# A change to a kernel

A Trainium2 kernel in raw Bass. Each change is traced through the code before it is run; then its result is given, and at the end why.

## The inputs

The reference program's inputs, by name, type and shape:

~~~text
x: float32 [16, 112, 256]
ctx_1024: float32 [16, 375, 256]
fside_BxSxS2_0: float32 [16, 112, 375]
mask_BxSxS2_ik1: int32 [16, 112, 375]
g_xattn: float32 [1]
g_ffn: float32 [1]
L0_xattn_wq_k: float32 [256, 256]
L0_xattn_wq_b: float32 [256]
L0_xattn_wk_k: float32 [256, 256]
L0_xattn_wk_b: float32 [256]
L0_xattn_wv_k: float32 [256, 256]
L0_xattn_wv_b: float32 [256]
L0_xattn_wo_k: float32 [256, 256]
L0_xattn_wo_b: float32 [256]
L0_ffn_norm_weight: float32 [256]
L0_ffn_router_w: float32 [8, 256]
L0_ffn_sw1: float32 [256, 1024]
L0_ffn_sb1: float32 [1024]
L0_ffn_sw2: float32 [1024, 256]
L0_ffn_sb2: float32 [256]
L0_ffn_ew1: float32 [8, 256, 1024]
L0_ffn_eb1: float32 [8, 1024]
L0_ffn_ew2: float32 [8, 1024, 256]
L0_ffn_eb2: float32 [8, 256]
~~~

## The kernel

This version passes the check below. Parts that the changes do not touch are left out, as marked.

~~~python
from contextlib import ExitStack
import concourse.bass as bass
from concourse import mybir
F32, F16, I32 = mybir.dt.float32, mybir.dt.float16, mybir.dt.int32
ALU = mybir.AluOpType
ACT = mybir.ActivationFunctionType
AX = mybir.AxisListType
P = 128
B, S, D = 16, 112, 256
S2, H = 375, 16
DH = D // H
T = B * S
NT = T // P
NTP = 8
KC = 3
KP = S2 // KC
ND = D // P
E, F = 8, 1024
NF = F // P
TILE = 256
ST = T // TILE
RT = (2 * T + E * (TILE - 1)) // TILE
ZT = -(-(RT + 2) // (B - 2))
ROWS = ZT * (B - 2) * TILE
assert ROWS >= (RT + 2) * TILE
RW = 2 * D + 4
YPAD = 4
YROWS = YPAD + 2 * T
SMALLS = 9
ZEROS = B - 2
QB = 4
QC = B // QB
Q_TILES = [range(-(-c * QB * S // P), -(-(c + 1) * QB * S // P)) for c in range(QC)]
W_ORDER = (1, 0, 2, 3)
HI, LO = 0, 1
PASSES = ((HI, HI), (HI, LO), (LO, HI))
ORDER = [h + d for h in range(0, H, 4) for d in (0, 2, 1, 3)]
SLOT = 64
STACK = 3 * DH
Q_PARTS, K_PARTS = (HI, LO, HI), (HI, HI, LO)
BACK = 2
LN_EPS, RMS_EPS = 1e-5, 1e-8
BIG = 3.0e38
def flamingo_block(nc, x, ctx, gp, mask, g_xattn, g_ffn, wq, bq, wk, bk, wv, bv, wo, bo, nw, router,
# ... lines 45 to 47 left out
    k_scratch = nc.dram_tensor("k_scratch", (B, H, STACK, S2), F16, kind="Internal").ap()
    q_scratch = nc.dram_tensor("q_scratch", (H, STACK, T), F16, kind="Internal").ap()
    x_sent = nc.dram_tensor("x_sent", (ROWS, RW), F16, kind="Internal").ap()
    y_back = nc.dram_tensor("y_back", (YROWS, D), F32, kind="Internal").ap()
    with ExitStack() as st:
        def sb(name, shape, dt):
            return st.enter_context(nc.sbuf_tensor(name, shape, dt))
        def sem(name):
            return st.enter_context(nc.semaphore(name))
# ... lines 57 to 65 left out
        q_stack = arena[:, :].bitcast(F16).rearrange("p (j t) -> p j t", j=H // 2)
        hid32 = arena[:, 0:NF * TILE].rearrange("p (f n) -> p f n", f=NF)
        hid = arena[:, NF * TILE:2 * NF * TILE].bitcast(F16).rearrange("p (a f n) -> p a f n", a=2, f=NF)
        back = arena[:, 0:NT * 2 * D].rearrange("p (i c d) -> p i c d", i=NT, c=2)
        xn2 = arena[:, 0:NT * D].rearrange("p (i d) -> p i d", i=NT)
# ... lines 71 to 111 left out
        before = sb("before", [P, 2, NTP + NT, E], F32)
# ... lines 113 to 115 left out
        est_i = sb("est_i", [P, 2, E], I32)
        tile_of = sb("tile_of", [P, E + 2], I32)
        token_row = sb("token_row", [P, NT], I32)
        words = sb("words", [P, TILE // P, 2], F32)
        dest = sb("dest", [P, TILE // P], I32)
        slots = sb("slots", [P, 2, NT], I32)
        w1s = sb("w1s", [P, ND, F], F32)
# ... lines 123 to 127 left out
        PAD = 2 * DH
# ... lines 129 to 131 left out
        NX = 2 * ND * F // 2 // D
        xin = sb("xin", [P, TILE // P, RW], F16)
        xT = sb("xT", [P, 2 * ND, TILE], F16)
        y_sb = sb("y_sb", [P, TILE // P, D], F32)
        zero = y_sb[:, :, :].rearrange("p a d -> p (a d)").bitcast(F16)
        ps = st.enter_context(nc.psum_tensor("ps", [P, 8, 512], F32))
        SC, PT, OB, PR = (0, 1), (2, 3), (4, 5), (6, 7)
        in_x, in_w = [sem(f"in_x{n}") for n in range(2)], [sem(f"in_wa{n}") for n in range(4)]
        in_small, in_bias = sem("in_small"), sem("in_bias")
        in_ctx = [sem(f"in_ctx{p}") for p in range(2)]
        in_mask = [sem(f"in_mask{p}") for p in range(2)]
        in_gp = [sem(f"in_gp{p}") for p in range(2)]
        consts = sem("consts")
        dve_step, act_step = sem("dve_step"), sem("act_step")
        dve_ask, act_ask, act_gave = sem("dve_ask"), sem("act_ask"), sem("act_gave")
# ... lines 147 to 170 left out
        w1_hi, w1_lo, w2_hi, w2_lo = sem("w1_hi"), sem("w1_lo"), sem("w2_hi"), sem("w2_lo")
        x_in = sem("x_in")
        xT_mm, xT_made = sem("xT_mm"), sem("xT_made")
        h_mm, h_relu, h_hi, h_split = sem("h_mm"), sem("h_relu"), sem("h_hi"), sem("h_split")
        y_mm, y_made, y_out, y_free = sem("y_mm"), sem("y_made"), sem("y_out"), sem("y_free")
        words_taken, word_made, dest_cmp = sem("words_taken"), sem("word_made"), sem("dest_cmp")
        back_in = [sem(f"back_in{n}") for n in range(NT // BACK)]
        mixed, out_done = sem("mixed"), sem("out_done")
        block = st.enter_context(nc.Block())
        SC_FREE, PROBS_FREE, PT_FREE, AT_FREE, O_FREE, Y_FREE = 2, 4, 2, 2, 2, 1
        def bank(n, rows, cols):
            return ps[0:rows, n, 0:cols]
        def turned_ctx(k):
            return ps[:, PR[k], 0:KC * P].bitcast(F16).rearrange("p (a c n) -> p a c n", a=2, c=KC)
        def turned_sums(p):
            return ps[:, OB[p], 256:256 + ND * S].rearrange("p (c q) -> p c q", c=ND)
        @block.sync
        def _(sp):
            half = NT // 2
            w_of = (wq, wk, wv, wo)
            def load_x(n):
                rows = slice(n * half * P, (n + 1) * half * P)
                sp.dma_start(x_sb[:, n * half:(n + 1) * half], x_rows[rows].rearrange("(i p) d -> p i d", p=P)).then_inc(in_x[n], 16)
            def load_attention_weights(n):
                sp.dma_start(wstage[:, n], w_of[n].rearrange("(c p) n -> p c n", p=P)).then_inc(in_w[n], 16)
            def load_context(b, p):
                sp.dma_start(ctx_in[:, p], ctx[bass.ds(b, 1)].rearrange("a (c p) d -> p (a c) d", p=KP)).then_inc(in_ctx[p], 16)
            def load_sides(b, p):
                sp.dma_start(mask_in[:, p], mask[bass.ds(b, 1)].rearrange("a q k -> q (a k)")).then_inc(in_mask[p], 16)
                sp.dma_start(gp_in[:, p], gp[bass.ds(b, 1)].rearrange("a q k -> q (a k)")).then_inc(in_gp[p], 16)
            load_x(0)
            load_context(0, 0)
            load_attention_weights(W_ORDER[0])
            load_x(1)
            for to, of in ((bcol_in[0:2, :], bq), (bcol_in[2:4, :], bk)):
                sp.dma_start(to, of.rearrange("(c p) -> c p", p=P)).then_inc(in_bias, 16)
            load_attention_weights(W_ORDER[1])
            load_sides(0, 0)
            load_attention_weights(W_ORDER[2])
            load_attention_weights(W_ORDER[3])
            smalls = [(bv_in[:, :], bv.rearrange("(a n) -> a n", a=1)),
                      (bo_bc[:, :], bo.partition_broadcast(P)),
                      (nw_bc[:, :], nw.partition_broadcast(P)),
                      (b1_in[0:E], eb1), (b1_in[E:E + 1], sb1.rearrange("(a n) -> a n", a=1)),
                      (r_in[:, :], router),
                      (gates[:, 0:1], g_xattn.partition_broadcast(P)),
                      (gates[:, 1:2], g_ffn.partition_broadcast(P)),
                      (sb2_bc[:, :], sb2.partition_broadcast(P))]
            for to, of in smalls:
                sp.dma_start(to, of).then_inc(in_small, 16)
            load_context(1, 1)
            load_sides(1, 1)
            def restack_keys(b, p):
                for m in range(ND):
                    high, low = sp.compute_val(7 * b + 3 + m), sp.compute_val(2 * b + 1 + m)
                    sp.wait_ge(in_x[0], 16)
                    sp.wait_ge(prep_act, high)
                    sp.wait_ge(prep_lo, low)
                    heads = k_scratch[bass.ds(b, 1), m * H // ND:(m + 1) * H // ND].rearrange("a h r k -> (a h) r k")
                    for n, c in enumerate(K_PARTS):
                        sp.dma_start(heads[:, n * DH:(n + 1) * DH], kT[:, c, m]).then_inc(k_out, 16)
                    sp.wait_ge(k_out, 96 * b + 48 * m + 48)
                    for par in range(2):
                        lo, pairs = par * SLOT, slice(m * H // 2 // ND, (m + 1) * H // 2 // ND)
                        sp.dma_start(kst[lo:lo + STACK, p, pairs], heads.rearrange("(j e) r k -> e r j k", e=2)[par]
                                     ).then_inc(k_in[p][m], 16)
            def load_weights(e):
                if e > 0:
                    sp.wait_ge(w1_lo, e + 1)
                sp.dma_start(w1s[:, :, :], ew1[e].rearrange("(c p) f -> p c f", p=P)).then_inc(in_w1, 16)
                if e > 0:
                    sp.wait_ge(w2_lo, e + 1)
                sp.dma_start(w2s[:, :, :], ew2[e].rearrange("(c p) d -> p c d", p=P)).then_inc(in_w2, 16)
            restack_keys(0, 0)
            sp.wait_ge(gap_zero, 1)
            def restack_queries(c):
                cols = slice(c * QB * S, (c + 1) * QB * S)
                sp.wait_ge(q_hi, ND * (c + 1))
                sp.wait_ge(q_lo, ND * (c + 1))
                for m in range(ND):
                    for n, a in enumerate(Q_PARTS):
                        sp.dma_start(q_scratch[m * H // ND:(m + 1) * H // ND, n * DH:(n + 1) * DH, cols], qT[:, a, m, cols]).then_inc(q_out, 16)
                sp.wait_ge(q_out, 96 * (c + 1))
                for par in range(2):
                    sp.dma_start(q_stack[par * SLOT:par * SLOT + STACK, :, cols],
                                 q_scratch[:, :, cols].rearrange("(j e) r t -> e r j t", e=2)[par]).then_inc(q_in[c], 16)
            restack_queries(0)
            sp.wait_ge(sent_zero, 1)
            def send_zeros(t):
                sp.dma_start(x_sent[bass.ds(t * ZT * TILE, ZT * TILE)].rearrange("(a p) c -> p a c", p=P),
                             zero[:, 0:RW].unsqueeze(1).to_broadcast([P, ZT * TILE // P, RW])).then_inc(z_done, 16)
            def step(t, p, more):
                if more:
                    turned, next_t = sp.compute_val(7 * t + 5), sp.compute_val(t + 1)
                    sp.wait_ge(in_x[0], 16)
                    sp.wait_ge(prep_mm, turned)
                    sp.wait_ge(ctx_lo, next_t)
                    sp.wait_ge(neg_made, next_t)
                    load_context(t + 2, p)
                    load_sides(t + 2, p)
                restack_keys(t + 1, 1 - p)
                if isinstance(t, int) and t + 1 < QC:
                    restack_queries(t + 1)
                if isinstance(t, int) and t + 1 == QC:
                    sp.wait_ge(small_T, 2)
                    sp.dma_start(w1s[:, :, :], sw1.rearrange("(c p) f -> p c f", p=P)).then_inc(in_w1, 16)
                    sp.wait_ge(w_lo, 4)
                    sp.dma_start(w2s[:, :, :], sw2.rearrange("(c p) d -> p c d", p=P)).then_inc(in_w2, 16)
                if more:
                    send_zeros(t)
            for t in range(QC + 1):
                step(t, t % 2, True)
            with sp.Fori(QC // 2, B // 2 - 2) as i:
                step(2 * i + 1, 1, True)
                step(2 * i + 2, 0, True)
            step(B - 3, 1, True)
            step(B - 2, 0, False)
            sp.wait_ge(w1_lo, 1)
            sp.wait_ge(w2_lo, 1)
            load_weights(0)
            sp.wait_ge(av_made, H // 2 * B + AT_FREE)
            sp.dma_start(b2_bc, eb2.partition_broadcast(P)).then_inc(in_b2, 16)
            def load_tile(r):
                sp.dma_start(xin[:, :, :], x_sent[bass.ds(r * TILE, TILE)].rearrange("(a p) c -> p a c", p=P)).then_inc(x_in, 16)
            load_weights(1)
            sp.wait_ge(scattered, 16 * 2 * NT)
            load_tile(0)
            sp.wait_ge(xT_mm, 1)
            sp.wait_ge(words_taken, 1)
            load_tile(1)
            sp.wait_ge(tiles_made, 1)
            for e in range(E):
                first = sp.value_load(tile_of[0:1, e:e + 1], min_val=e, max_val=RT)
                end = sp.value_load(tile_of[0:1, e + 1:e + 2], min_val=e + 1, max_val=RT)
                if e + 2 < E:
                    load_weights(e + 2)
                with sp.Fori(first, end) as r:
                    taken = sp.compute_val(r + 2)
                    sp.wait_ge(in_x[0], 16)
                    sp.wait_ge(xT_mm, taken)
                    sp.wait_ge(words_taken, taken)
                    load_tile(r + 2)
            done = sp.compute_val(end + Y_FREE)
            sp.wait_ge(in_x[0], 16)
            sp.wait_ge(y_free, done)
            for n in range(NT // BACK):
                sp.dma_start(back[:, n * BACK:(n + 1) * BACK].rearrange("p i c d -> p i (c d)"),
                             y_back[YPAD + n * BACK * 2 * P:YPAD + (n + 1) * BACK * 2 * P].rearrange("(i p c) d -> p i (c d)", p=P, c=2)
                             ).then_inc(back_in[n], 16)
            for n in range(NT // BACK):
                sp.wait_ge(mixed, (n + 1) * BACK)
                rows, tiles = slice(n * BACK * P, (n + 1) * BACK * P), slice(n * BACK, (n + 1) * BACK)
                sp.dma_start(out_rows[rows].rearrange("(i p) d -> p i d", p=P), x_sb[:, tiles]).then_inc(out_done, 16)
            sp.wait_ge(out_done, 16 * NT // BACK)
        @block.gpsimd
        def _(pool):
            pool.memset(ident[:, :], 0.0).then_inc(consts, 1)
            pool.wait_ge(consts, 1)
            pool.affine_select(out=ident[:, :], in_=ident[:, :], compare_op=ALU.not_equal, fill=1.0,
                               base=0, pattern=[[-1, P]], channel_multiplier=1).then_inc(consts, 1)
            pool.wait_ge(consts, 2)
            pool.tensor_copy(ident16[:, :], ident[:, :]).then_inc(consts, 1)
            pool.memset(ones16[:, :], 1.0).then_inc(consts, 1)
            pool.wait_ge(consts, 4)
            pool.memset(arena[32:64, :], 0.0).then_inc(gap_zero, 1)
            pool.wait_ge(gap_zero, 1)
            def make_neg(b, p, n):
                loaded = pool.compute_val(16 * n)
                pool.wait_ge(consts, 4)
                pool.wait_ge(in_mask[p], loaded)
                pool.tensor_scalar(neg[:, p], mask_in[:, p], 1.0e9, -1.0e9, ALU.mult, ALU.add).then_inc(neg_made, 1)
            def take_queries(b, p):
                rows = slice(0, SLOT + STACK)
                pool.tensor_copy(qb[rows, p], q_stack[rows, :, bass.ds(b * S, S)]).then_inc(qb_made, 1)
            def split_context(b, p, n, turned):
                loaded = pool.compute_val(16 * n)
                now = pool.compute_val(b + 1)
                pool.wait_ge(consts, 4)
                pool.wait_ge(in_ctx[p], loaded)
                if turned is not None:
                    pool.wait_ge(prep_mm, turned)
                pool.tensor_copy(ctx_pair[:, HI], ctx_in[:, p]).then_inc(ctx_hi, 1)
                pool.wait_ge(consts, 4)
                pool.wait_ge(ctx_hi, now)
                pool.tensor_tensor(ctx_pair[:, LO], ctx_in[:, p], ctx_pair[:, HI], ALU.subtract).then_inc(ctx_lo, 1)
            split_context(0, 0, 1, None)
            make_neg(0, 0, 1)
            for w in (w1, w2):
                pool.memset(w[:, 1].rearrange("p a n c -> p (a n c)").bitcast(F32), 0.0).then_inc(pad_zero, 1)
            split_context(1, 1, 1, ND)
            make_neg(1, 1, 1)
            pool.memset(zero, 0.0).then_inc(sent_zero, 1)
            pool.wait_ge(gap_zero, 1)
            pool.wait_ge(q_in[0], 32)
            take_queries(0, 0)
            take_queries(1, 1)
            pool.memset(tri[:, :], 0.0).then_inc(consts, 1)
            pool.wait_ge(consts, 5)
            pool.affine_select(out=tri[:, :], in_=tri[:, :], compare_op=ALU.is_ge, fill=1.0,
                               base=0, pattern=[[-1, P]], channel_multiplier=1).then_inc(consts, 1)
            for e in range(E):
                pool.memset(order[:, e:e + 1], float(E - e)).then_inc(sum_zero, 1)
            pool.memset(before[:, :, :, :], 0.0).then_inc(sum_zero, 1)
            pool.memset(est[:, :, :], 0.0).then_inc(sum_zero, 1)
            pool.iota(token_row[:, :], [[2 * P, NT]], base=YPAD, channel_multiplier=2).then_inc(sum_zero, 1)
            pool.wait_ge(sum_zero, E + 3)
            def step(t, p, n):
                turned = pool.compute_val(7 * t + 9)
                split_context(t + 2, p, n, turned)
                done = pool.compute_val(16 * t + 16 + SC_FREE)
                pool.wait_ge(consts, 4)
                pool.wait_ge(sc_read, done)
                make_neg(t + 2, p, n)
                take_queries(t + 2, p)
            for t in range(4):
                if t == 2:
                    pool.wait_ge(q_in[1], 32)
                step(t, t % 2, t // 2 + 2)
            for c in range(2, QC):
                pool.wait_ge(q_in[c], 32)
            with pool.Fori(2, B // 2 - 1) as i:
                step(2 * i, 0, i + 2)
                step(2 * i + 1, 1, i + 2)
            pool.wait_ge(in_w1, 16)
            pool.tensor_copy(w1[:, 0, HI], w1s[:, :, :]).then_inc(w1_hi, 1)
            pool.wait_ge(in_w2, 16)
            pool.tensor_copy(w2[:, 0, HI], w2s[:, :, :]).then_inc(w2_hi, 1)
            def split_low(n, p):
                pool.wait_ge(w1_hi, n + 1)
                pool.tensor_tensor(w1[:, p, LO], w1s[:, :, :], w1[:, p, HI], ALU.subtract).then_inc(w1_lo, 1)
                pool.wait_ge(w2_hi, n + 1)
                pool.tensor_tensor(w2[:, p, LO], w2s[:, :, :], w2[:, p, HI], ALU.subtract).then_inc(w2_lo, 1)
# ... lines 403 to 412 left out
            for i in range(NT):
                for j in range(2):
                    pool.indirect_dma_start(x_sent[:, :], bass.IndirectOffsetOnAxis(ap=slots[:, j, i:i + 1], axis=0),
                                            xpair[:, i], None).then_inc(scattered, 16)
            pool.wait_ge(tiles_made, 1)
            for e in range(E):
                first = pool.value_load(tile_of[0:1, e:e + 1], min_val=e, max_val=RT)
                end = pool.value_load(tile_of[0:1, e + 1:e + 2], min_val=e + 1, max_val=RT)
                if e + 1 < E:
                    split_low(e + 2, e % 2)
                with pool.Fori(first, end) as r:
                    made, gone = pool.compute_val(2 * r + 2 * ST + 4), pool.compute_val(32 * r + 32)
                    pool.wait_ge(consts, 4)
                    pool.wait_ge(y_made, made)
                    for a in range(TILE // P):
                        pool.indirect_dma_start(y_back[:, :], bass.IndirectOffsetOnAxis(ap=dest[:, a:a + 1], axis=0),
                                                y_sb[:, a], None).then_inc(y_out, 16)
                    pool.wait_ge(consts, 4)
                    pool.wait_ge(y_out, gone)
                    pool.sem_inc(y_free, 1)
        @block.scalar
        def _(act):
            def weights_high(n):
                act.wait_ge(in_w[n], 16)
                act.activation(wpair[:, n, HI], wstage[:, n], ACT.Copy, scale=0.25 if n == 0 else 1.0).then_inc(w_hi, 1)
            def turned_high(tiles):
                for i in tiles:
                    act.wait_ge(xn_T, i + 1)
                    act.activation(xnT[:, HI, :, i * P:(i + 1) * P], bank(i % 4, P, D).rearrange("p (c t) -> p c t", c=ND),
                                   ACT.Copy).then_inc(xn_hi, 1)
            def queries_high(c):
                for m in range(ND):
                    act.wait_ge(q_mm, ND * c + m + 1)
                    act.activation(qT[:, HI, m, c * QB * S:(c + 1) * QB * S], bank(OB[m], P, QB * S), ACT.Identity,
                                   bias=bcol[:, m:m + 1]).then_inc(q_hi, 1)
            def prep_piece(b, k, p):
# ... lines 449 to 460 left out
                    if isinstance(b, int) and b == 0:
                        act.wait_ge(pad_zero, 2)
                    act.activation(head_columns(p, 0, 2), bank(PR[1], KP, 2 * D).rearrange("p (c h d) -> p c h d", c=2, h=H),
                                   ACT.Copy).then_inc(prep_act, 1)
                else:
                    act.activation(head_columns(p, 2, 3), bank(PR[0], KP, D).rearrange("p (c h d) -> p c h d", c=1, h=H),
                                   ACT.Copy).then_inc(prep_act, 1)
            def head_columns(p, first, end):
                return values_pad[p][:, first:end, 0:H * PAD].rearrange("p c (h e) -> p c h e", h=H)[:, :, :, DH:PAD]
            def take_sums(t, p):
                act.wait_ge(rT_mm, t + 1)
                act.wait_ge(o_read, t + O_FREE)
                act.activation(rT[:, :, :], turned_sums(p), ACT.Copy).then_inc(rT_made, 1)
            def split_out(t):
                act.wait_ge(o_read, t + 1 + O_FREE)
                act.activation(oT[:, HI, :, bass.ds(t * S, S)], o32[:, :, :], ACT.Copy).then_inc(oT_hi, 1)
            weights_high(W_ORDER[0])
            act.wait_ge(small_T, 1)
            act.activation(bcol[:, 0:2], bank(PR[0], P, 4)[:, 0:2], ACT.Copy, scale=0.25).then_inc(small_out, 1)
            act.activation(bcol[:, 2:4], bank(PR[0], P, 4)[:, 2:4], ACT.Copy).then_inc(small_out, 1)
            weights_high(W_ORDER[1])
            act.wait_ge(dve_ask, 1)
            act.activation(nrm[:, 1], nrm[:, 0], ACT.Sqrt).then_inc(act_gave, 1)
            for k in range(4):
                prep_piece(0, k, 0)
            turned_high(Q_TILES[0])
            turned_high(Q_TILES[1])
            queries_high(0)
            weights_high(W_ORDER[2])
            weights_high(W_ORDER[3])
            act.wait_ge(in_small, 16 * SMALLS)
            act.activation(bv_pair[:, HI], bv_in[:, :], ACT.Copy).then_inc(w_hi, 1)
            for c in range(1, QC):
                if c + 1 < QC:
                    turned_high(Q_TILES[c + 1])
                queries_high(c)
            for k in range(4, 7):
                prep_piece(0, k, 0)
            act.wait_ge(small_T, 3)
            act.activation(b1[:, :, :], bank(PT[0], P, NF * (E + 1)).rearrange("p (f e) -> p f e", f=NF), ACT.Copy).then_inc(small_out, 1)
            act.activation(routerT[:, HI], bank(PT[1], P, ND * E).rearrange("p (c e) -> p c e", c=ND), ACT.Copy).then_inc(small_out, 1)
            act.activation(gates[:, :], gates[:, :], ACT.Tanh).then_inc(act_gave, 1)
            def step(t, p, first=False, prep=True):
                act.wait_ge(rr_made, t + 1)
                pieces = {2: 0, 3: 1, 6: 2, 8: 3, 11: 4, 14: 5}
                for n in range(H):
                    act.wait_ge(sc_read, 16 * t + n + 1 + SC_FREE)
                    act.activation(probs[:, n % 4], probs[:, n % 4], ACT.Exp, bias=negmax[:, p, n:n + 1], scale=-1.0,
                                   accum_out=rowsum[:, p, ORDER[n]:ORDER[n] + 1]).then_inc(exp_made, 1)
                    if n == 0 and not first:
                        prep_piece(t, 6, p)
                    if prep and n in pieces:
                        prep_piece(t + 1, pieces[n], 1 - p)
                    if n == 5 and not first:
                        take_sums(t - 1, 1 - p)
                    if n == 8 and not first:
                        split_out(t - 1)
            step(0, 0, first=True)
            with act.Fori(0, B // 2 - 1) as i:
                step(2 * i + 1, 1)
                step(2 * i + 2, 0)
            step(B - 1, 1, prep=False)
            take_sums(B - 1, 1)
            split_out(B - 1)
            act.wait_ge(dve_ask, 2)
            act.activation(nrm[:, 1], nrm[:, 0], ACT.Sqrt).then_inc(act_gave, 1)
            def turned(i):
                act.wait_ge(n2_T, i + 1)
                act.activation(x2T[:, :, :, i * P:(i + 1) * P].rearrange("p a c t -> p (a c) t"),
                               ps[:, i % 4, 0:D].bitcast(F16).rearrange("p (c t) -> p c t", t=P), ACT.Copy).then_inc(n2_Ts, 1)
            act.wait_ge(root_made, 1)
            for i in range(NT):
                act.wait_ge(n2_made, i + 1)
                act.activation(xpair[:, i, 0:D], xn2[:, i], ACT.Copy, scale=nrm[:, 2, i:i + 1]).then_inc(n2_hi, 1)
                if i >= 2:
                    turned(i - 2)
            turned(NT - 2)
            turned(NT - 1)
            def split_high(n, p):
                act.wait_ge(in_w1, 16 * n + 16)
                act.activation(w1[:, p, HI], w1s[:, :, :], ACT.Copy).then_inc(w1_hi, 1)
            def activate(i, e):
                for f in range(NF):
                    act.wait_ge(h_mm, NF * i + (f | 1) + 1)
                    act.activation(hid32[:, f], ps[:, f // 2 % 4, f % 2 * TILE:(f % 2 + 1) * TILE], ACT.Relu,
                                   bias=b1[:, f, e:e + 1]).then_inc(h_relu, 1)
            def take_tile(r):
                act.wait_ge(xT_mm, r + 1)
                act.activation(xT[:, :, :], ps[:, 6, 0:2 * TILE].bitcast(F16).rearrange("p (c t) -> p c t", c=2 * ND),
                               ACT.Copy).then_inc(xT_made, 1)
            activate(0, E)
            split_high(1, 1)
            with act.Fori(1, ST) as i:
                activate(i, E)
            take_tile(0)
            act.wait_ge(dve_ask, 3)
            act.activation(top[:, 6:8], top[:, 6:8], ACT.Exp, scale=-1.0).then_inc(act_gave, 1)
            act.wait_ge(tiles_made, 1)
            for e in range(E):
                first = act.value_load(tile_of[0:1, e:e + 1], min_val=e, max_val=RT)
                end = act.value_load(tile_of[0:1, e + 1:e + 2], min_val=e + 1, max_val=RT)
                if e + 1 < E:
                    split_high(e + 2, e % 2)
                with act.Fori(first, end) as r:
                    activate(r + ST, e)
                    take_tile(r + 1)
        @block.tensor
        def _(pe):
            pe.wait_ge(consts, 3)
            pe.wait_ge(in_bias, 32)
            pe.transpose(bank(PR[0], P, 4), bcol_in[:, :], ident[0:4, 0:4]).then_inc(small_T, 1)
            def turn_x(tiles):
                for i in tiles:
                    pe.wait_ge(xn_made, i + 1)
                    if i >= 4:
                        pe.wait_ge(xn_lo, i - 3)
                    for c in range(ND):
                        mm = pe.transpose(ps[:, i % 4, c * P:(c + 1) * P], xn[:, i % NX, c * P:(c + 1) * P], ident[:, :])
                    mm.then_inc(xn_T, 1)
            def queries(c):
                pe.wait_ge(w_lo, 2)
                pe.wait_ge(xn_hi, Q_TILES[c].stop)
                pe.wait_ge(xn_lo, Q_TILES[c].stop)
                for m in range(ND):
                    if c > 0:
                        pe.wait_ge(q_lo, ND * (c - 1) + m + 1)
                    parts = [(w, a, k) for k in range(ND) for w, a in PASSES]
                    for j, (w, a, k) in enumerate(parts):
                        mm = pe.matmul(bank(OB[m], P, QB * S), wpair[:, 0, w, k, m * P:(m + 1) * P],
                                       xnT[:, a, k, c * QB * S:(c + 1) * QB * S], start=(j == 0), stop=(j == len(parts) - 1))
                    mm.then_inc(q_mm, 1)
            def turn_ctx(b, k):
                if k == 0:
                    pe.wait_ge(ctx_lo, b + 1)
                    if isinstance(b, int) and b == 0:
                        pe.wait_ge(small_out, 2)
                    else:
                        pe.wait_ge(prep_act, 7 * b)
                for a in range(2):
                    for c in range(KC):
                        mm = pe.transpose(turned_ctx(k)[:, a, c, 0:KP], ctx_pair[:, a, c, k * P:(k + 1) * P], ident16[0:KP, 0:KP])
                mm.then_inc(prep_mm, 1)
            def keys(b, m, part):
                if part == 0:
                    pe.wait_ge(prep_act, 7 * b + 2)
                    if isinstance(b, int) and b == 0 and m == 0:
                        pe.wait_ge(w_lo, 1)
                for j, (w, a) in enumerate(PASSES):
                    mm = pe.matmul(bank(PR[m], P, S2), wpair[:, 1, w, part, m * P:(m + 1) * P], ctxT[:, a, part],
                                   start=(part == 0 and j == 0), stop=(part == 1 and j == 2))
                if part == 1:
                    mm.then_inc(prep_mm, 1)
            def turn_gp(b, p, n):
                pe.wait_ge(in_gp[p], 16 * n)
                pe.wait_ge(prep_lo, 2 * b + 1)
                for c in range(KC):
                    mm = pe.transpose(ps[0:KP, PR[0], c * S:(c + 1) * S], gp_in[:, p, c * KP:(c + 1) * KP], ident[0:S, 0:S])
                mm.then_inc(prep_mm, 1)
            def vals(b, c, part):
                if c == 0 and part == 0:
                    pe.wait_ge(prep_lo, 2 * b + 2)
                    if isinstance(b, int) and b == 0:
                        pe.wait_ge(w_lo, 5)
                        pe.wait_ge(consts, 4)
                if c == 2 and part == 0:
                    pe.wait_ge(prep_act, 7 * b + 5)
                to = ps[0:KP, PR[0] if c == 2 else PR[1], c % 2 * D:c % 2 * D + D]
                if part == 0:
                    for a in range(2):
                        pe.matmul(to, ones16[0:1, 0:KP], bv_pair[0:1, a], start=(a == 0), stop=False)
                for j, (a, w) in enumerate(PASSES):
                    mm = pe.matmul(to, ctxT[:, a, part, c * KP:(c + 1) * KP], wpair[:, 2, w, part], start=False, stop=(part == 1 and j == 2))
                if part == 1 and c > 0:
                    mm.then_inc(prep_mm, 1)
            def prep_slot(b, n, p, loads):
                if n < 2:
                    turn_ctx(b, n)
                elif 3 <= n < 7:
                    keys(b, (n - 3) // 2, (n - 3) % 2)
                elif n == 8:
                    turn_gp(b, p, loads)
                elif 9 <= n < 15:
                    vals(b, (n - 9) // 2, (n - 9) % 2)
            def turn_sums(t, p):
                pe.wait_ge(rr_made, t + 1 + O_FREE)
                for c in range(ND):
                    mm = pe.transpose(turned_sums(p)[:, c], rrow[:, c * H // ND:(c + 1) * H // ND].rearrange("q h d -> q (h d)"),
                                      ident[0:S, 0:S])
                mm.then_inc(rT_mm, 1)
            def scores(t, n, p, loaded=None):
                h = ORDER[n]
                if n % (H // ND) == 0:
                    pe.wait_ge(k_in[p][n // (H // ND)], loaded)
                if n == 0:
                    pe.wait_ge(qb_made, t + 1)
                pe.wait_ge(sc_read, 16 * t + n + 1)
                rows = slice(h % 2 * SLOT, h % 2 * SLOT + STACK)
                pe.matmul(bank(SC[n % 2], S, S2), qb[rows, p, h // 2], kst[rows, p, h // 2], start=True, stop=True).then_inc(sc_made, 1)
            def turn_probs(t, n):
                pe.wait_ge(exp_made, 16 * t + n + 1)
                pe.wait_ge(pt_read, 16 * t + n + 1)
                for c in range(KC):
                    mm = pe.transpose(ps[0:KP, PT[n % 2], c * S:(c + 1) * S], probs[:, n % 4, c * KP:(c + 1) * KP], ident[0:S, 0:S])
                mm.then_inc(pt_made, 1)
            def values(t, n, p):
# ... lines 666 to 669 left out
                for c in range(KC):
                    for k in (n, n + 1):
                        h = ORDER[k]
                        half, row = h // (H // ND), h % (H // ND) // 2 * PAD
                        first = h * PAD + (DH if h % 2 == 0 else 0)
                        mm = pe.matmul(ps[row:row + PAD, OB[p], half * S:(half + 1) * S], values_pad[p][:, c, first:first + PAD],
                                       probsT[:, k % 4, c], start=(h % 2 == 0 and c == 0), stop=(h % 2 == 1 and c == KC - 1))
                mm.then_inc(av_made, 1)
# ... lines 678 to 696 left out
            for n in range(4):
                scores(0, n, 0, 32)
            def step(t, p, loads, loaded, loaded_next, first=False, prep=True):
                for n in range(H):
                    turn_probs(t, n)
                    if n + 4 < H:
                        scores(t, n + 4, p, loaded)
                    elif prep:
                        scores(t + 1, n + 4 - H, 1 - p, loaded_next)
                    if n % 2 == 0:
                        if n > 0:
                            values(t, n - 2, p)
                        elif not first:
                            values(t - 1, H - 2, 1 - p)
                    if n == 3 and not first:
                        turn_sums(t - 1, 1 - p)
                    if prep:
                        prep_slot(t + 1, n, 1 - p, loads)
            pe.wait_ge(small_out, 4)
            pe.wait_ge(w_lo, 6)
            step(0, 0, 1, 32, 32, first=True)
            with pe.Fori(0, B // 2 - 1) as i:
                step(2 * i + 1, 1, i + 2, i * 32 + 32, i * 32 + 64)
                step(2 * i + 2, 0, i + 2, i * 32 + 64, i * 32 + 64)
# ... lines 721 to 733 left out
            def route(i):
                pe.wait_ge(n2_Ts, i + 1)
                parts = [(a, w, k) for k in range(ND) for a in range(2) for w in range(2)]
                for j, (a, w, k) in enumerate(parts):
                    mm = pe.matmul(ps[:, PR[1], P + i * E:P + (i + 1) * E], x2T[:, a, k, i * P:(i + 1) * P], routerT[:, w, k],
                                   start=(j == 0), stop=(j == len(parts) - 1))
                mm.then_inc(rl_mm, 1)
# ... lines 741 to 752 left out
            def turn_tile(r):
                pe.wait_ge(x_in, 16 * r + 16)
                for a in range(TILE // P):
                    for c in range(2 * ND):
                        mm = pe.transpose(ps[:, 6, 0:2 * TILE].bitcast(F16)[:, c * TILE + a * P:c * TILE + (a + 1) * P],
                                          xin[:, a, c * P:(c + 1) * P], ident16[:, :])
                mm.then_inc(xT_mm, 1)
            def hidden(p, rows):
                for f in range(NF):
                    parts = [(w, a, k) for k in range(ND) for w, a in PASSES]
                    for j, (w, a, k) in enumerate(parts):
                        mm = pe.matmul(ps[:, f // 2 % 4, f % 2 * TILE:(f % 2 + 1) * TILE], w1[:, p, w, k, f * P:(f + 1) * P],
                                       rows(a, k), start=(j == 0), stop=(j == len(parts) - 1))
                    mm.then_inc(h_mm, 1)
            def results(i, p):
                for a in range(TILE // P):
                    pe.wait_ge(y_made, 2 * i + a + 1)
                    for f in range(NF):
                        if a == 0 and f % 2 == 0:
                            pe.wait_ge(h_split, (NF // 2) * i + f // 2 + 1)
                        for j, (u, w) in enumerate(PASSES):
                            mm = pe.matmul(ps[:, 4 + a, 0:D], hid[:, u, f, a * P:(a + 1) * P], w2[:, p, w, f],
                                           start=(f == 0 and j == 0), stop=(f == NF - 1 and j == 2))
                    mm.then_inc(y_mm, 1)
            def shared_tile(i):
                hidden(0, lambda a, k: x2T[:, a, k, bass.ds(i * TILE, TILE)])
                if isinstance(i, int) and i == 0:
                    rank_pairs()
                if isinstance(i, int) and i == ST - 1:
                    turn_tile(0)
                results(i, 0)
            def rank_pairs():
                pe.wait_ge(consts, 6)
                pe.wait_ge(cnt_made, 1)
                rk = bank(PR[1], P, NT * E)
                pe.matmul(rk, tri[:, :], count16[:, 0].rearrange("p i e -> p (i e)"), start=True, stop=False)
                pe.matmul(rk, ones16[:, :], count16[:, 1].rearrange("p i e -> p (i e)"), start=False, stop=True).then_inc(rank_mm, 1)
                pe.matmul(ps[:, PR[1], NT * E:(NT + 1) * E], ones16[:, :], count16[:, 2, 0], start=True, stop=True).then_inc(rank_mm, 1)
            pe.wait_ge(w1_lo, 1)
            pe.wait_ge(w2_lo, 1)
            shared_tile(0)
            with pe.Fori(1, ST - 1) as i:
                shared_tile(i)
            shared_tile(ST - 1)
            pe.wait_ge(tiles_made, 1)
            for e in range(E):
                first = pe.value_load(tile_of[0:1, e:e + 1], min_val=e, max_val=RT)
                end = pe.value_load(tile_of[0:1, e + 1:e + 2], min_val=e + 1, max_val=RT)
                p = (e + 1) % 2
                pe.wait_ge(w1_lo, e + 2)
                pe.wait_ge(w2_lo, e + 2)
                with pe.Fori(first, end) as r:
                    pe.wait_ge(xT_made, r + 1)
                    hidden(p, lambda a, k: xT[:, a * ND + k])
# ... lines 807 to 809 left out
        def _(dve):
            steps = [0]
            def then(ins):
                steps[0] += 1
                ins.then_inc(dve_step, 1)
                dve.wait_ge(dve_step, steps[0])
            def inverse_root(gave):
                dve.wait_ge(act_gave, gave)
                then(dve.reciprocal(nrm[:, 3], nrm[:, 1]))
                then(dve.tensor_tensor(nrm[:, 3], nrm[:, 3], nrm[:, 0], ALU.mult))
                then(dve.tensor_tensor(nrm[:, 3], nrm[:, 3], nrm[:, 1], ALU.add))
                then(dve.tensor_scalar(nrm[:, 3], nrm[:, 3], 0.5, None, ALU.mult))
                then(dve.reciprocal(nrm[:, 2], nrm[:, 3]))
            for i in range(NT):
                if i % (NT // 2) == 0:
                    dve.wait_ge(in_x[i // (NT // 2)], 16)
                last = dve.bn_stats(stats[:, i], x_sb[:, i])
            then(last)
# ... lines 828 to 831 left out
            def weights_low(n):
                dve.wait_ge(w_hi, W_ORDER.index(n) + 1)
                if n == 0:
                    dve.scalar_tensor_tensor(wpair[:, 0, LO], wstage[:, 0], 0.25, wpair[:, 0, HI], ALU.mult, ALU.subtract).then_inc(w_lo, 1)
                else:
                    dve.tensor_tensor(wpair[:, n, LO], wstage[:, n], wpair[:, n, HI], ALU.subtract).then_inc(w_lo, 1)
            def norm_x(tiles):
                for i in tiles:
                    if i >= NX:
                        dve.wait_ge(xn_T, i - NX + 1)
                    dve.tensor_scalar(xn[:, i % NX], x_sb[:, i], mv[:, i, 0:1], nrm[:, 2, i:i + 1], ALU.subtract, ALU.mult).then_inc(xn_made, 1)
            def turned_low(tiles):
                for i in tiles:
                    dve.wait_ge(xn_hi, i + 1)
                    cols = slice(i * P, (i + 1) * P)
                    dve.tensor_tensor(xnT[:, LO, :, cols], bank(i % 4, P, D).rearrange("p (c t) -> p c t", c=ND),
                                      xnT[:, HI, :, cols], ALU.subtract).then_inc(xn_lo, 1)
            def queries_low(c):
                for m in range(ND):
                    dve.wait_ge(q_hi, ND * c + m + 1)
                    cols = slice(c * QB * S, (c + 1) * QB * S)
                    dve.scalar_tensor_tensor(qT[:, LO, m, cols], bank(OB[m], P, QB * S), bcol[:, m:m + 1], qT[:, HI, m, cols],
                                             ALU.add, ALU.subtract).then_inc(q_lo, 1)
            def keys_low(b, m):
                dve.wait_ge(prep_act, 7 * b + 3 + m)
                dve.scalar_tensor_tensor(kT[:, LO, m], bank(PR[m], P, S2), bcol[:, 2 + m:3 + m], kT[:, HI, m],
                                         ALU.add, ALU.subtract).then_inc(prep_lo, 1)
# ... lines 859 to 887 left out
            def mask_scores(t, n, p):
                if n == 0:
                    dve.wait_ge(neg_made, t + 1)
                head = dve.compute_val(16 * t + n + 1)
                dve.wait_ge(neg_made, 1)
                dve.wait_ge(sc_made, head)
                dve.wait_ge(pt_made, head)
                dve.tensor_tensor_reduce(probs[:, n % 4], bank(SC[n % 2], S, S2), neg[:, p], -1.0, BIG, ALU.add, ALU.min,
                                         negmax[:, p, n:n + 1]).then_inc(sc_read, 1)
            def weigh(t, n, p):
                dve.wait_ge(pt_made, 16 * t + n + 1 + PROBS_FREE)
                dve.wait_ge(av_made, 8 * t + n // 2 - 1 + AT_FREE)
                dve.tensor_tensor(probsT[:, n % 4], bank(PT[n % 2], KP, KC * S).rearrange("p (c q) -> p c q", c=KC),
                                  gpT[:, p], ALU.mult).then_inc(pt_read, 1)
            def invert_sums(t, p):
                dve.wait_ge(exp_made, 16 * t + 16)
                if not (isinstance(t, int) and t == 0):
                    dve.wait_ge(rT_mm, t)
                dve.reciprocal(rinv[:, :], rowsum[:, p]).then_inc(ri_made, 1)
                dve.wait_ge(ri_made, t + 1)
                dve.tensor_copy(rrow[:, :, :], rinv[:, :].unsqueeze(2).to_broadcast([S, H, DH])).then_inc(rr_made, 1)
            def divide(t, p):
                dve.wait_ge(av_made, 8 * t + 8 + AT_FREE)
                dve.wait_ge(rT_made, t + 1)
                dve.tensor_tensor(o32[:, :, :], bank(OB[p], P, ND * S).rearrange("p (c q) -> p c q", c=ND), rT[:, :, :],
                                  ALU.mult).then_inc(o_read, 1)
            def split_out(t):
                dve.wait_ge(oT_hi, t + 1)
                cols = bass.ds(t * S, S)
                dve.tensor_tensor(oT[:, LO, :, cols], o32[:, :, :], oT[:, HI, :, cols], ALU.subtract).then_inc(oT_lo, 1)
            for n in range(3):
                mask_scores(0, n, 0)
            def step(t, p, first=False, prep=True):
                for n in range(H):
                    if n + 3 < H:
# ... lines 923 to 926 left out
                    if prep and n in (5, 7):
                        keys_low(t + 1, (n - 5) // 2)
                    if n == 1 and not first:
                        invert_sums(t - 1, 1 - p)
                    if n == 6 and not first:
                        divide(t - 1, 1 - p)
                    if n == 9 and not first:
                        split_out(t - 1)
            step(0, 0, first=True)
            with dve.Fori(0, B // 2 - 1) as i:
                step(2 * i + 1, 1)
                step(2 * i + 2, 0)
# ... lines 939 to 957 left out
            def center(tiles):
                for i in tiles:
                    dve.scalar_tensor_tensor(xn2[:, i], x_sb[:, i], mv[:, i, 0:1], nw_bc[:, :], ALU.subtract, ALU.mult).then_inc(n2_made, 1)
# ... lines 961 to 971 left out
            def spread(col):
                return col.unsqueeze(2).to_broadcast([P, NT, E])
            def choose(src, n):
                then(dve.tensor_reduce(top[:, n], src, AX.X, ALU.max))
                then(dve.tensor_tensor(rt[:, 3], src, spread(top[:, n]), ALU.is_equal))
                then(dve.tensor_tensor(rt[:, 3], rt[:, 3], order[:, :].unsqueeze(1).to_broadcast([P, NT, E]), ALU.mult))
                then(dve.tensor_reduce(top[:, 2 + n], rt[:, 3], AX.X, ALU.max))
                then(dve.tensor_tensor(rt[:, n], rt[:, 3], spread(top[:, 2 + n]), ALU.is_equal))
            def running(buf, n, pad, steps):
                for k in range(steps):
                    src, to = buf(k % 2), buf((k + 1) % 2)
                    then(dve.tensor_tensor(to[:, pad:pad + n], src[:, pad:pad + n], src[:, pad - 2 ** k:pad - 2 ** k + n], ALU.add))
# ... lines 984 to 992 left out
            def place_pairs():
                dve.wait_ge(rank_mm, 2)
                then(dve.tensor_scalar(est_i[:, 0, :], ps[:, PR[1], NT * E:(NT + 1) * E], 1.0, float(TILE - 1), ALU.max, ALU.add))
                then(dve.tensor_scalar(est_i[:, 1, :], est_i[:, 0, :], TILE.bit_length() - 1, None, ALU.arith_shift_right))
                then(dve.tensor_copy(est[:, 0, E:2 * E], est_i[:, 1, :]))
                running(lambda k: est[:, k], E, E, 3)
                dve.tensor_copy(tile_of[:, 0:E + 1], est[:, 1, E - 1:2 * E]).then_inc(tiles_made, 1)
                then(dve.tensor_scalar(est[:, 4, 0:E], est[:, 1, E - 1:2 * E - 1], float(TILE), None, ALU.mult))
                then(dve.tensor_tensor(rt[:, 4], bank(PR[1], P, NT * E).rearrange("p (i e) -> p i e", e=E),
                                       est[:, 4, 0:E].unsqueeze(1).to_broadcast([P, NT, E]), ALU.add))
# ... lines 1003 to 1008 left out
            def split_hidden(i):
                for g in range(NF // 2):
                    two = slice(2 * g, 2 * g + 2)
                    dve.wait_ge(h_relu, NF * i + 2 * g + 2)
                    dve.tensor_copy(hid[:, HI, two], hid32[:, two]).then_inc(h_hi, 1)
                    dve.wait_ge(h_hi, (NF // 2) * i + g + 1)
                    dve.tensor_tensor(hid[:, LO, two], hid32[:, two], hid[:, HI, two], ALU.subtract).then_inc(h_split, 1)
            def split_high(n, p):
                dve.wait_ge(in_w2, 16 * n + 16)
                dve.tensor_copy(w2[:, p, HI], w2s[:, :, :]).then_inc(w2_hi, 1)
            def shared_tile(i):
                split_hidden(i)
                for a in range(TILE // P):
                    dve.wait_ge(y_mm, 2 * i + a + 1)
                    row = bass.ds(2 * i + a, 1)
                    dve.scalar_tensor_tensor(x_sb[:, row].rearrange("p a d -> p (a d)"), ps[:, 4 + a, 0:D], gates[:, 1:2],
                                             x_sb[:, row].rearrange("p a d -> p (a d)"), ALU.mult, ALU.add).then_inc(y_made, 1)
# ... lines 1026 to 1032 left out
            then(dve.tensor_tensor(x_sb[:, :, :], x_sb[:, :, :], sb2_bc[:, :].unsqueeze(1).to_broadcast([P, NT, D]), ALU.add))
            with dve.Fori(3, ST) as i:
                shared_tile(i)
            dve.wait_ge(act_gave, 4)
# ... lines 1037 to 1045 left out
            def take_words(r):
                dve.wait_ge(x_in, 16 * r + 16)
                dve.tensor_copy(words[:, :, :], xin[:, :, 2 * D:RW].bitcast(F32)).then_inc(words_taken, 1)
            take_words(0)
            dve.wait_ge(tiles_made, 1)
            for e in range(E):
                first = dve.value_load(tile_of[0:1, e:e + 1], min_val=e, max_val=RT)
                end = dve.value_load(tile_of[0:1, e + 1:e + 2], min_val=e + 1, max_val=RT)
                if e + 1 < E:
                    split_high(e + 2, e % 2)
                with dve.Fori(first, end) as r:
                    split_hidden(r + ST)
                    dve.wait_ge(words_taken, r + 1)
                    dve.wait_ge(y_free, r + Y_FREE)
                    dve.scalar_tensor_tensor(dest[:, :], words[:, :, 1], float(E - e), words[:, :, 0], ALU.not_equal, ALU.add).then_inc(dest_cmp, 1)
                    dve.wait_ge(dest_cmp, 2 * r + 1)
                    dve.tensor_scalar(dest[:, 1:2], dest[:, 1:2], 2.0, None, ALU.max).then_inc(dest_cmp, 1)
                    take_words(r + 1)
                    for a in range(TILE // P):
                        dve.wait_ge(y_mm, 2 * r + 2 * ST + a + 1)
                        dve.tensor_tensor(y_sb[:, a], ps[:, 4 + a, 0:D], b2_bc[:, e], ALU.add).then_inc(y_made, 1)
# ... lines 1067 to 1071 left out
_INS = ['x', 'ctx_1024', 'fside_BxSxS2_0', 'mask_BxSxS2_ik1', 'g_xattn', 'g_ffn', 'L0_xattn_wq_k', 'L0_xattn_wq_b',
# ... lines 1073 to 1075 left out
_OUTS = [((B, S, D), 'float32')]
def kernel(**inputs):
    import numpy as _np
    import concourse.bacc as _bacc
    from concourse import mybir as _mybir
    from concourse.bass_utils import run_bass_kernel_spmd as _run
    nc = _bacc.Bacc("TRN2", target_bir_lowering=False, num_devices=1)
    arrays, args = {}, []
    for name in _INS:
        a = _np.ascontiguousarray(inputs[name])
        arrays[f"in_{name}_dram"] = a
        args.append(nc.dram_tensor(f"in_{name}_dram", a.shape, _mybir.dt.from_np(a.dtype), kind="ExternalInput").ap())
    for i, (shape, dtype) in enumerate(_OUTS):
        dt = _mybir.dt.from_np(_np.dtype(dtype))
        args.append(nc.dram_tensor(f"out_{i}_dram", shape, dt, kind="ExternalOutput").ap())
# ... lines 1091 to 1095 left out
~~~

## The check

Each version is built for the chip and then run in the instruction-level simulator with its race detector on. The run must end, and the outputs must be finite and agree with the reference within bounds. A version can fail by a data race, a semaphore race, a deadlock, NaN or inf, wrong values, a read of memory that it has not written, or a refusal by the build. The simulator fills memory that was never written with NaN and refuses most reads of bytes that still belong to an earlier tile.

## Change 1, to the kernel above

~~~diff
--- before.py
+++ after.py
@@ -290,26 +290,13 @@
             load_weights(0)
             sp.wait_ge(av_made, H // 2 * B + AT_FREE)
             sp.dma_start(b2_bc, eb2.partition_broadcast(P)).then_inc(in_b2, 16)
-            def load_tile(r):
-                sp.dma_start(xin[:, :, :], x_sent[bass.ds(r * TILE, TILE)].rearrange("(a p) c -> p a c", p=P)).then_inc(x_in, 16)
             load_weights(1)
             sp.wait_ge(scattered, 16 * 2 * NT)
-            load_tile(0)
-            sp.wait_ge(xT_mm, 1)
-            sp.wait_ge(words_taken, 1)
-            load_tile(1)
+            sp.dma_start(xin[:, :, :], x_sent[0:TILE].rearrange("(a p) c -> p a c", p=P)).then_inc(x_in, 16)
             sp.wait_ge(tiles_made, 1)
-            for e in range(E):
-                first = sp.value_load(tile_of[0:1, e:e + 1], min_val=e, max_val=RT)
-                end = sp.value_load(tile_of[0:1, e + 1:e + 2], min_val=e + 1, max_val=RT)
-                if e + 2 < E:
-                    load_weights(e + 2)
-                with sp.Fori(first, end) as r:
-                    taken = sp.compute_val(r + 2)
-                    sp.wait_ge(in_x[0], 16)
-                    sp.wait_ge(xT_mm, taken)
-                    sp.wait_ge(words_taken, taken)
-                    load_tile(r + 2)
+            for e in range(2, E):
+                load_weights(e)
+            end = sp.value_load(tile_of[0:1, E:E + 1], min_val=E, max_val=RT)
             done = sp.compute_val(end + Y_FREE)
             sp.wait_ge(in_x[0], 16)
             sp.wait_ge(y_free, done)
@@ -548,13 +535,17 @@
                 act.wait_ge(xT_mm, r + 1)
                 act.activation(xT[:, :, :], ps[:, 6, 0:2 * TILE].bitcast(F16).rearrange("p (c t) -> p c t", c=2 * ND),
                                ACT.Copy).then_inc(xT_made, 1)
+            def load_tile(r):
+                act.dma_start(xin[:, :, :], x_sent[bass.ds(r * TILE, TILE)].rearrange("(a p) c -> p a c", p=P)).then_inc(x_in, 16)
             activate(0, E)
             split_high(1, 1)
             with act.Fori(1, ST) as i:
                 activate(i, E)
-            take_tile(0)
             act.wait_ge(dve_ask, 3)
             act.activation(top[:, 6:8], top[:, 6:8], ACT.Exp, scale=-1.0).then_inc(act_gave, 1)
+            take_tile(0)
+            act.wait_ge(words_taken, 1)
+            load_tile(1)
             act.wait_ge(tiles_made, 1)
             for e in range(E):
                 first = act.value_load(tile_of[0:1, e:e + 1], min_val=e, max_val=RT)
@@ -564,6 +555,10 @@
                 with act.Fori(first, end) as r:
                     activate(r + ST, e)
                     take_tile(r + 1)
+                    taken = act.compute_val(r + 2)
+                    act.wait_ge(consts, 3)
+                    act.wait_ge(words_taken, taken)
+                    load_tile(r + 2)
         @block.tensor
         def _(pe):
             pe.wait_ge(consts, 3)
~~~

### Trace

1. Hunks, in diff order.
 - SP tail: `def load_tile` goes. The first load of `xin` becomes a static `x_sent[0:TILE]` copy with `x_in` +16. SP's waits on `xT_mm` and `words_taken` go, with its loads of tiles 1 and later and its per-expert `Fori`. `load_weights(2..7)` now run in a straight line, and `end` is read once from `tile_of[0:1, E:E + 1]`.
 - ACT prologue: `load_tile` is defined on `act`. `take_tile(0)` moves after the `dve_ask` 3 wait and the Exp on `top[:, 6:8]`. Then come a `words_taken` 1 wait and `load_tile(1)`.
 - ACT expert loop: after `take_tile(r + 1)` it gains `taken = r + 2`, waits on `consts` 3 and `words_taken`, and `load_tile(r + 2)`.

2. First load. `sp.wait_ge(scattered, 16 * 2 * NT)` still stands before it. NT is 14, so the count is 448, every scatter issued in `for i in range(NT)` by two. The slice covers rows 0 to 255, as `bass.ds(0, 256)` did. The destination is [128, 2, 516] F16 and the rearranged source is the same shape. Nothing changes in this access.

3. Does ACT's later read of `x_sent` see the scatters? ACT never waits on `scattered`. The chain is: SP passes `scattered` 448, then its DMA raises `x_in` to 16. PE's `turn_tile(0)` waits `x_in` 16 and raises `xT_mm` to 1. ACT's `take_tile(0)` waits `xT_mm` 1 before `load_tile(1)`. Order is carried through completions at each link. The wait tying the zero fill to the scatters is in the left-out lines; the diff does not touch it.

4. Is `xin` free when ACT overwrites it? Two readers exist: PE transposes and DVE `take_words`.
 - Prologue, tile 1: PE has read tile 0 once `xT_mm` is 1, which `take_tile(0)` waits for. DVE has read it once `words_taken` is 1, waited directly.
 - Trip r=0: tile 2 overwrites tile 1. `take_tile(1)` waits `xT_mm` 2; `words_taken` must be 2, and DVE reaches that with `take_words(1)`.
 - Trip r=9: tile 11 needs `xT_mm` 11 and `words_taken` 11, both waited.
 - Last trip, r = end-1: tile end+1 needs both counts at end+1. The same values as the removed SP waits.
 The removed explicit `xT_mm` wait is therefore supplied by `take_tile`.

5. That supply is indirect: the `xT_mm` wait stands before the activation, not directly before the DMA. Could the DMA trigger run ahead? A DMA is issued by the sequencer, while engine instructions may wait in the engine queue, as the Trainium skill's page on advanced engine details says. If `act.wait_ge(xT_mm, r + 1)` is its own instruction on ACT's stream, it blocks the sequencer and everything later. As printed, it is a separate call made on `act` before the activation. Only a builder that folded it into the activation could let the DMA pass, and no printed line shows that. This remains the riskiest point, without a line that turns it into a failure. The DMA does not read `xT`, so the activation's completion does not matter to it.

6. Does `x_in` mix increments? SP gives the first 16, ACT's DMAs all the rest. ACT issues tile 1 only after PE and DVE have both passed `x_in` 16. Tile 2 is issued only after `xT_mm` 2 and `words_taken` 2, so both have passed 32. At most one load is in flight, and the skill's hazard of two in-flight DMAs filling one count (its DMA page) does not arise.

7. Deadlock in the ACT prologue? ACT now waits `dve_ask` 3 before giving `xT_made` 1. Waiters on `xT_made` are PE's expert loop. PE's shared tiles, including `turn_tile(0)` at ST-1 = 6 and `results(6, 0)`, do not need it. DVE's shared tiles need `h_relu` and `y_mm`, both available since `activate(6)` precedes the wait. The raise of `dve_ask` is left out, but `act_gave` 4 comes only from this Exp, and in the old order Exp already had to follow the same ask. DVE waits `act_gave` 4, gets it earlier than before, and goes on to `take_words(0)` on `x_in` 16. Then ACT passes `words_taken` 1.

8. Deadlock in the loop? Trip r=0 on ACT: `activate(7, 0)` needs `h_mm` from PE's `hidden`, which needs `xT_made` 1, given. `take_tile(1)` needs `xT_mm` 2, and its transposes need `x_in` 32, whose load was issued in the prologue. The `turn_tile` call inside PE's loop is left out; where it stands is unchanged. `words_taken` 2 comes from DVE's trip 0 after `split_hidden(7)`, whose `h_relu` counts ACT has already given, and after `y_free` 0+Y_FREE = 1. SP's final wait `end + Y_FREE` and DVE's `y_free` use are untouched; the increment giving the initial 1 is in unseen lines. Trip r: `y_free` r+1 comes from pool's trip r-1, which needs `y_made` of trip r-1, never ACT's DMA of trip r. `take_words(r+1)` stands before DVE's `y_mm` wait, so ACT is not held by the results. No cycle closes.

9. Experts with no tiles: `first` would equal `end`. The estimate uses `ALU.max` with 1 anyway. All engines with a per-expert loop read the same `tile_of` columns.

10. Weight loads in a straight line. `load_weights(2)` waits `w1_lo` 3, raised by pool `split_low(2, 0)` at e=0, which itself waits `w1_hi` 3. So both readers of `w1s` are finished. `w2_lo` 3 does the same for `w2s`. `load_weights(7)` waits 8, raised at pool e=5. The removed gating by `tile_of` protected nothing else. SP may now sit in these waits, but no other engine needs SP for tiles any more.
 `in_w1` reaches 16n+16 one load at a time, because load n+1 follows `w1_lo` n+1, which follows its use.

11. `end` on SP: column E, after `tiles_made`, written by `tile_of[:, 0:E + 1]`. It is the value that e=7 read as `e + 1`. `done` = end+1, and `back` is loaded over the arena after all `y_free`, as before. The unused tile end+1 is read in bounds: `ROWS >= (RT + 2) * TILE`. Its completion was awaited by nobody previously either, and no printed line writes `xin` afterwards.

12. PSUM bank 6: PE rewrites it for tile r+1 only after `xT_made` r+1. Delaying `take_tile(0)` past Exp keeps this. `place_pairs` in its printed part uses bank 7.

13. Legality: a plain, non-casting F16 DMA from ACT is HWDGE, which the skill's DMA page allows, with 128 partitions and short descriptor counts. `consts` 3 is long reached; PE waits for the same value. A few more ACT registers are needed per loop; no limit is shown that they exceed.

14. Weighing: no race, count error or cycle was found. The riskiest access is ACT's `load_tile(r + 2)` over `xin` while PE transposes tile r+1. It is closed by `act.wait_ge(xT_mm, r + 1)` in `take_tile(r + 1)` together with `act.wait_ge(words_taken, taken)`. The residual doubt is the indirect wait of step 5, then ACT register pressure. The forecast is that the version passes.

Verdict before the run: it passes the check (chance of passing: 80 in 100).

### Result

The version failed with a semaphore race.

~~~text
SemaphoreRace: The program ends on core 0 but no engine of the core is ordered after these semaphore increments. Wait for each on core 0 before the program ends (a plain Pool drain also waits for Pool's own DMAs):
  semaphore $189 x_in: Activation (I-2336) (incremented it to 304)
~~~

## Trying a fix

The message says that nothing at the program's end is ordered after the `x_in` increment to 304, raised by an Activation DMA. 304 is 16 * 19, so tiles 0 to 18 were loaded and `end` is 17. ACT's last trip, r = 16, issues `load_tile(18)`. The last printed DVE wait, in `take_words(17)`, asks for 288. Step 11 saw that unread load but took it as harmless. Before the change SP issued it, ahead of its own `back` and `out_rows` DMAs, and waited on `out_done`, which likely ordered it. The added `load_tile(r + 2)` on ACT has no later ACT DMA behind it. A repair needs a wait for 16 * end + 32. SP already holds `end` and waits last, so one wait there suffices. No other printed DMA moved to ACT.

~~~diff
--- before.py
+++ after.py
@@ -298,7 +298,8 @@
                 load_weights(e)
             end = sp.value_load(tile_of[0:1, E:E + 1], min_val=E, max_val=RT)
-            done = sp.compute_val(end + Y_FREE)
+            done, loaded = sp.compute_val(end + Y_FREE), sp.compute_val(16 * end + 32)
             sp.wait_ge(in_x[0], 16)
             sp.wait_ge(y_free, done)
+            sp.wait_ge(x_in, loaded)
             for n in range(NT // BACK):
                 sp.dma_start(back[:, n * BACK:(n + 1) * BACK].rearrange("p i c d -> p i (c d)"),
~~~

The new SP wait counts every `x_in` increment: 16 for each of tiles 0 to `end` + 1, which is 304 when `end` is 17. ACT issues the last load without needing anything from SP's tail, so no cycle closes. The new risks are one more SP register value and a second fault that the end-of-program report hid. Both weigh little, since `compute_val` on such expressions is used in pairs elsewhere on SP. Chance of passing: 88 in 100.

The patched version passed the check.

The run confirms that a wait for 16 * `end` + 32 on SP removes the report; the patched version was not run on a chip. The patch cures the fault and keeps the loads on ACT. It also holds SP's `back` loads until the surplus load has landed, which the rule does not ask for; the wait could stand after them, or in ACT's tail. "No other printed DMA moved to ACT" is too wide: `load_tile(1)` moved too. How SP's old tail gave order was guessed.

## Why change 1 failed

The rule comes from the message: some engine has to be ordered after every DMA's semaphore increment before the program ends, even when nothing reads what the transfer brought.

Before the change, the surplus load went out on SP's queue, and SP ended with `sp.wait_ge(out_done, 16 * NT // BACK)` for later DMAs of that queue. That tail likely gave the order.

Harm on a chip is unclear, as the surplus data has no printed reader. The Trainium skill's page on DMA wants a DMA semaphore at 0 at its first use, which an increment that lands after the end could upset.

The trace in hindsight. Step 11 met the fault and dismissed it: "Its completion was awaited by nobody previously either, and no printed line writes `xin` afterwards." It checked whether the bytes were reused, not whether the increment was ordered before the end. It also took the old state as equal without comparing what each engine does after its last load: SP went on to more DMAs and an `out_done` wait, while ACT's block ends with `load_tile(r + 2)`.

Step 14 repeated the slip with "no race, count error or cycle was found". Step 6's claim of one load in flight holds, but it says nothing about waiting for the last one. Step 5's doubt about the indirect `xT_mm` wait was not the reported fault: the patched version keeps that order unchanged and passes.

To carry over. When a change moves a semaphore increment to another engine or queue, count the increments against the largest awaited value. Where some DMA increments are left over, as with a surplus prefetch, check that an engine is still ordered after the last of them before the program ends, by a wait on that semaphore or by another chain.
